# A change to a kernel

A Trainium2 kernel in raw Bass. Each change is traced through the code before it is run; then its result is given, and at the end why.

## The inputs

From the reference program:

~~~python
kernel_name = 'mk_recurrent_d2_jaxref_r4_2d5036'
~~~

The reference program's inputs, by name, type and shape:

~~~text
L0_attn_x: float32 [8, 1024, 256]
L0_attn_W: float32 [256, 768]
L0_ffn_gate_w: float32 [8, 256]
L0_ffn_wg: float32 [8, 256, 64]
L0_ffn_wu: float32 [8, 256, 64]
L0_ffn_wd: float32 [8, 64, 256]
L1_attn_W_qkv: float32 [256, 768]
L1_attn_W_out: float32 [256, 256]
L1_attn_b_out: float32 [256]
L1_ffn_attn_mask: bool [1024, 1024]
L1_ffn_Wg: float32 [256, 16]
L1_ffn_Wq: float32 [16, 256, 64]
L1_ffn_bq: float32 [16, 64]
L1_ffn_Wkv: float32 [16, 256, 128]
L1_ffn_bkv: float32 [16, 128]
L1_ffn_Wo: float32 [16, 64, 256]
L1_ffn_bo: float32 [256]
L1_ffn_ln_g: float32 [256]
L1_ffn_ln_b: float32 [256]
~~~

## The kernel

This version passes the check below. Parts that the changes do not touch are left out, as marked.

~~~python
from contextlib import ExitStack
import concourse.bass as bass
from concourse import mybir
F32 = mybir.dt.float32
F32R = mybir.dt.float32r
BF16 = mybir.dt.bfloat16
I32 = mybir.dt.int32
U32 = mybir.dt.uint32
ALU = mybir.AluOpType
ACT = mybir.ActivationFunctionType
AX_X = mybir.AxisListType.X
P = 128
# ... lines 13 to 20 left out
def program(nc, x, W, gate_w, wg, wu, wd, W_qkv, W_out, b_out, ln_g, ln_b, out):
# ... lines 22 to 35 left out
    with ExitStack() as whole:
# ... lines 37 to 44 left out
        z.before = sb("before", [P, P], BF16)
# ... lines 46 to 61 left out
        z.w2 = sb("w2", [P, z.KD, 3 * z.D])
        z.wo = sb("wo", [P, z.KD, z.D])
        z.bout = sb("bout", [P, z.D])
        z.lng = sb("lng", [P, z.D])
        z.lnb = sb("lnb", [P, z.D])
        experts(nc, z, W_qkv, W_out, b_out, ln_g, ln_b)
# ... lines 68 to 76 left out
def pipeline(eng, first, step, last, units, slots):
    for n in range(first, slots):
# ... lines 79 to 82 left out
    for n in range(units - slots, last + 1):
        step(n, n % slots, n // slots)
def mm3(nc, out, lhs, rhs, first, last, **kw):
    nc.tensor.matmul(out, lhs[0], rhs[0], start=first, stop=False, **kw)
    nc.tensor.matmul(out, lhs[0], rhs[1], start=False, stop=False, **kw)
    return nc.tensor.matmul(out, lhs[1], rhs[0], start=False, stop=last, **kw)
def first_layer(nc, z, W, gate_w, wg, wu, wd):
    KD, D, E, NK, NV = z.KD, z.D, z.E, z.NK, z.NV
    UT = 2
    UNITS = z.TILES // UT
    ROW = z.L // (UT * P)
# ... lines 94 to 96 left out
    V_LAG = ROW + 2
# ... lines 98 to 100 left out
    with ExitStack() as ctx:
# ... lines 102 to 167 left out
        at = lambda i, ahead: (i + ahead) % SLOTS
# ... lines 169 to 177 left out
        run = lambda eng, first, step, last: pipeline(eng, first, step, last, UNITS, SLOTS)
# ... lines 179 to 187 left out
        def _(sp):
            def step(n, i, r):
                m = n + 5
                if there(m):
                    if there(m, X_SLOTS):
                        sp.wait_ge(g["xn_ready"], m - X_SLOTS + 1)
                    sp.dma_start(xa[:, at(i, 5) % X_SLOTS], x_units[m]).then_inc(x_loaded[at(i, 5) % X_SLOTS], 16)
                if isinstance(m, int) and m == 1:
                    sp.dma_start(w_s[:], W.rearrange("(k p) n -> p k n", p=P)).then_inc(g["w_loaded"], 16)
                    sp.dma_start(gate_s, gate_w).then_inc(g["gate_loaded"], 16)
                if isinstance(m, int) and m == 4:
                    for k in range(KD):
                        for half, src in ((0, wg), (1, wu)):
                            sp.dma_start(z.wgu[:, k, :, half * z.DE:(half + 1) * z.DE],
                                         src[:, k * P:(k + 1) * P, :].rearrange("e p d -> p e d")).then_inc(g["moe_w_loaded"], 16)
                    for half in range(2):
                        sp.dma_start(z.wdn[half * z.DE:(half + 1) * z.DE], wd.rearrange("e d h -> d e h")).then_inc(g["moe_w_loaded"], 16)
                    sp.wait_ge(g["zeroed"], 1)
                    for e in range(E):
                        sp.dma_start(z.sorted_dram.ap()[e * z.REGION:e * z.REGION + P, :], zeros).then_inc(g["zeros_stored"], 16)
            run(sp, -5, step, UNITS - 1)
            sp.wait_ge(g["moe_w_loaded"], 16 * (2 * KD + 2))
            sp.wait_ge(g["zeros_stored"], 16 * E)
        @block.tensor
        def _(pe):
# ... lines 213 to 259 left out
            def sums(n, i, r):
                if there(n):
                    pe.wait_ge(g["xn_split"], n + 1)
                    pe.wait_ge(g["k_split"], n + 1)
                    first, last = i % ROW == 0, i % ROW == ROW - 1
                    if first and there(n, 1):
                        pe.wait_ge(g["kv_split"], r * TWO + i // ROW)
                    for t in range(UT):
                        st, en = first and t == 0, last and t == UT - 1
# ... lines 269 to 272 left out
                    if last:
# ... lines 274 to 329 left out
        def _(act):
# ... lines 331 to 395 left out
            def round_weights():
                act.wait_ge(g["w_loaded"], 16)
                for dst, src in weights:
                    if src is gate_ps:
                        act.wait_ge(g["gate_turned"], 1)
                    nc.scalar.activation(dst[:, 0], src, ACT.Copy).then_inc(g["rounded"], 1)
# ... lines 402 to 422 left out
        def _(dve):
# ... lines 424 to 553 left out
            def split_weights():
                for k, (dst, src) in enumerate(weights):
                    dve.wait_ge(g["rounded"], k + 1)
                    nc.vector.tensor_tensor(dst[:, 1], src, dst[:, 0].bitcast(F32), ALU.subtract).then_inc(g["split"], 1)
# ... lines 558 to 595 left out
            def step(n, i, r):
                late, ahead = (n - V_LAG - 1, at(i, -V_LAG - 1)), (n + 3, at(i, 3))
# ... lines 598 to 609 left out
                norm_stats(*ahead)
                meet_halves(*ahead)
# ... lines 612 to 614 left out
                square_difference(*ahead)
                cap_keys(n, i)
                variance(*ahead)
                fill_keys(n, i)
                variance_eps(*ahead)
# ... lines 620 to 630 left out
        def _(pool):
# ... lines 632 to 652 left out
                    for t in range(UT):
                        k = i % CU * UT + t
                        nc.gpsimd.indirect_dma_start(
                            out=z.sorted_dram.ap(), out_offset=bass.IndirectOffsetOnAxis(ap=row_u[:, i // CU, k:k + 1], axis=0),
                            in_=xn[:, i, t, :], in_offset=None).then_inc(scattered[i], 16)
            def step(n, i, r):
                norm_scale(n + 2, at(i, 2))
                if isinstance(n, int) and n == -1:
                    for dst, src in ((z.ones, ones_s[:, 0:2]), (z.ones_b, ones_s), (z.before, tri_s), (z.causal, causal_s),
                                     (z.ident_b, z.ident[:]), (z.slot_id, ids[:])):
                        nc.gpsimd.tensor_copy(dst[:], src).then_inc(g["cast"], 1)
                placed(n - SCATTER_LAG, at(i, -SCATTER_LAG), r if i >= SCATTER_LAG else r - 1)
                split_q(n - 1, at(i, -1))
                scatter(n - SCATTER_LAG, at(i, -SCATTER_LAG))
                split_xn(n, i)
            nc.gpsimd.memset(z.ident[:], 0.0).then_inc(g["blank"], 1)
            nc.gpsimd.memset(tri_s, 1.0).then_inc(g["blank"], 1)
            nc.gpsimd.memset(causal_s, 0.0).then_inc(g["blank"], 1)
            pool.wait_ge(g["blank"], 3)
            nc.gpsimd.affine_select(out=z.ident[:], in_=z.ident[:], compare_op=ALU.not_equal, fill=1.0, base=0,
                                    pattern=[[-1, P]], channel_multiplier=1).then_inc(g["consts"], 1)
            nc.gpsimd.affine_select(out=tri_s, in_=tri_s, compare_op=ALU.is_gt, fill=0.0, base=0,
                                    pattern=[[1, P]], channel_multiplier=-1).then_inc(g["consts"], 1)
            nc.gpsimd.affine_select(out=causal_s, in_=causal_s, compare_op=ALU.is_ge, fill=MASKED, base=0,
                                    pattern=[[-1, P]], channel_multiplier=1).then_inc(g["consts"], 1)
            nc.gpsimd.memset(ones_s, 1.0).then_inc(g["consts"], 1)
            nc.gpsimd.iota(ids[:], pattern=[[1, z.SLOTS]], base=0, channel_multiplier=0).then_inc(g["consts"], 1)
            nc.gpsimd.memset(z.neg_half[:], -0.5)
            for e in range(E):
                nc.gpsimd.memset(z.first_rank[:, :, e:e + 1], float(E - e))
                nc.gpsimd.memset(z.region0[:, e:e + 1], float(e * z.REGION + P))
                nc.gpsimd.memset(z.next_row[:, e:e + 1], float(e * z.REGION + P))
            nc.gpsimd.memset(z.place[:, z.TILES:], 0.0).then_inc(g["consts"], 1)
            nc.gpsimd.memset(zeros, 0.0).then_inc(g["zeroed"], 1)
            pool.wait_ge(g["consts"], 6)
            run(pool, -2, step, UNITS - 1 + SCATTER_LAG)
            for i in range(SLOTS):
                pool.wait_ge(scattered[i], 16 * UT * UNITS // SLOTS)
def experts(nc, z, W_qkv, W_out, b_out, ln_g, ln_b):
    KD, D, E, DE, SLOTS = z.KD, z.D, z.E, z.DE, z.SLOTS
    QUAD = 4
    PAIRS = SLOTS // 2
    ROUNDS = PAIRS // QUAD
    assert PAIRS == ROUNDS * QUAD
    with ExitStack() as ctx:
        sb, ps, sems = scope(nc, ctx)
        shift_all = sb("shift_all", [P, z.TILES, E])
        shift = sb("shift", [P, z.TILES])
        xg = sb("xg", [P, QUAD, 2, D])
        xgt = sb("xgt", [P, QUAD, KD, 2, P])
        gate = sb("gate", [P, 2, 2, DE])
        hid = sb("hid", [P, 2, 2, 2, DE])
        hidt = sb("hidt", [P, 2, 2, P], F32R)
        wdn2 = sb("wdn2", [P, 2, E, D], F32R)
        th = sb("th", [P, 2, 2, D])
        y = sb("y", [P, QUAD, 2, D])
        t_ps = ps("t_ps", [P, 2, KD, 2, P])
        gu_ps = ps("gu_ps", [P, 2, 512])
        ht_ps = ps("ht_ps", [P, 2, 512])
        y_ps = ps("y_ps", [P, 2, 2, D])
        g = sems("weights_loaded shifts_ready shift_found t_ready t_copied gu_ready gate_relu squared hid_ready ht_ready ht_rounded ht_copied y_ready "
                 "y_tanh silu_ready wdn_rounded wdn_split")
        loaded = [[ctx.enter_context(nc.semaphore(f"loaded{u}_{i}")) for i in range(QUAD)] for u in range(2)]
        stored = [ctx.enter_context(nc.semaphore(f"stored{i}")) for i in range(QUAD)]
        block = ctx.enter_context(nc.Block())
        y_rows = z.expert_dram.ap().rearrange("(n u p) d -> n p u d", u=2, p=P)
        def load(eng, n, i, u):
            first = eng.value_load(z.row_i[0:1, bass.ds(n * 2 + u, 1)], min_val=0, max_val=E * z.REGION - P)
            eng.dma_start(xg[:, i, u, :], z.sorted_dram.ap()[bass.ds(first, P), :]).then_inc(loaded[u][i], 16)
        def load_again(eng, n, i, u):
            eng.wait_ge(g["t_ready"], n + i - QUAD + 1)
            load(eng, n + i, i, u)
        def load_first(eng, u):
            for i in range(QUAD):
                load(eng, i, i, u)
            for i in range(QUAD):
                load_again(eng, QUAD, i, u)
        @block.sync
        def _(sp):
            def store(n, i):
# ... lines 733 to 742 stand in the diff
                        load_again(sp, r * QUAD + 2 * QUAD, i, 0)
                    if i == QUAD:
                        store(r * QUAD, i - 2)
# ... lines 746 to 751 stand in the diff
            for i in range(QUAD):
                sp.wait_ge(stored[i], 16 * ROUNDS)
            sp.wait_ge(g["weights_loaded"], 16 * 5)
        @block.gpsimd
        def _(pool):
            load_first(pool, 1)
            with pool.Fori(0, ROUNDS - 2) as r:
                for i in range(QUAD):
                    load_again(pool, r * QUAD + 2 * QUAD, i, 1)
        @block.tensor
        def _(pe):
            def turn(n, i, reused):
                for u in range(2):
                    pe.wait_ge(loaded[u][i], (n - i) * (16 // QUAD) + 16)
                if reused:
                    pe.wait_ge(g["t_copied"], n - 1)
                for k in range(KD):
                    for u in range(2):
                        t = nc.tensor.transpose(t_ps[:, i % 2, k, u, :], xg[:, i, u, k * P:(k + 1) * P], z.ident[:])
                t.then_inc(g["t_ready"], 1)
            def gate_up(n, i, e, reused):
                pe.wait_ge(g["t_copied"], n + 1)
                if reused:
                    pe.wait_ge(g["hid_ready"], n - 1)
                for u in range(2):
                    for k in range(KD):
                        m = nc.tensor.matmul(gu_ps[:, i % 2, u * 2 * DE:(u + 1) * 2 * DE], xgt[:, i, k, u, :],
                                             z.wgu[:, k, bass.ds(e[u], 1), :].rearrange("p a f -> p (a f)"),
                                             start=(u == 0 and k == 0), stop=(k == KD - 1), skip_group_check=True)
                m.then_inc(g["gu_ready"], 1)
            def turn_hidden(n, i, reused):
                pe.wait_ge(g["hid_ready"], n + 1)
                if reused:
                    pe.wait_ge(g["ht_copied"], n - 1)
                for u in range(2):
                    t = nc.tensor.transpose(ht_ps[:, i % 2, u * P:(u + 1) * P], hid[:, i % 2, u].rearrange("p c f -> p (c f)"), z.ident[:])
                t.then_inc(g["ht_ready"], 1)
            def down(n, i, e, reused):
                pe.wait_ge(g["ht_copied"], n + 1)
                if reused:
                    pe.wait_ge(g["silu_ready"], n - 1)
                for u in range(2):
                    for part in range(2):
                        m = nc.tensor.matmul(y_ps[:, i % 2, u, :], hidt[:, i % 2, u, :],
                                             wdn2[:, part, bass.ds(e[u], 1), :].rearrange("p a h -> p (a h)"),
                                             start=(u == 0 and part == 0), stop=(part == 1), skip_group_check=True)
                m.then_inc(g["y_ready"], 1)
            owners = [pe.alloc_register(f"owner{j}") for j in range(2 * QUAD)]
            earlier = {i: [pe.alloc_register(f"earlier{i}_{u}") for u in range(2)] for i in (2, 3)}
            def load_owners(r):
                pe.load(owners, z.owners_i[0:1, bass.ds(r * 2 * QUAD, 2 * QUAD)])
            def four_pairs(r, first, last):
                n = r * QUAD
                e = [None] * QUAD
                def expert(register):
                    return pe.snap(register, min_val=0, max_val=E - 1)
                def know(i):
                    e[i] = [expert(o) for o in owners[2 * i:2 * i + 2]]
                def up(i):
                    gate_up(n + i, i, e[i], not first or i >= 2)
                def dn(i):
                    down(n + i, i, e[i], not first or i >= 2)
                def turns(i):
                    if not last:
                        turn(n + QUAD + i, i, True)
                    turn_hidden(n + i, i, not first or i >= 2)
                def earlier_down(i):
                    if first:
                        turn(i, i, True)
                    else:
                        down(n - QUAD + i, i, [expert(o) for o in earlier[i]], True)
                know(0)
                up(0)
                earlier_down(2)
# ... lines 826 to 843 stand in the diff
                turns(3)
                if last:
                    dn(2)
                    dn(3)
            load_owners(0)
            for i in range(2):
                turn(i, i, False)
            pe.wait_ge(g["wdn_split"], 1)
            four_pairs(0, True, False)
            with pe.Fori(1, ROUNDS - 1) as r:
                four_pairs(r, False, False)
            four_pairs(ROUNDS - 1, False, True)
        @block.scalar
        def _(act):
            def copy_turned(n, i, reused):
                act.wait_ge(g["t_ready"], n + 1)
                if reused:
                    act.wait_ge(g["gu_ready"], n - QUAD + 1)
                nc.scalar.activation(xgt[:, i], t_ps[:, i % 2], ACT.Copy).then_inc(g["t_copied"], 1)
            def relu(n, i):
                act.wait_ge(g["gu_ready"], n + 1)
                o = gu_ps[:, i % 2, 0:4 * DE].rearrange("p (u f) -> p u f", u=2)
                nc.scalar.activation(gate[:, i % 2], o[:, :, 0:DE], ACT.Relu).then_inc(g["gate_relu"], 1)
            def copy_hidden(n, i):
                act.wait_ge(g["ht_ready"], n + 1)
                nc.scalar.activation(hidt[:, i % 2], ht_ps[:, i % 2, 0:2 * P].rearrange("p (u t) -> p u t", u=2), ACT.Copy).then_inc(g["ht_rounded"], 1)
            def tanh(n, i):
                act.wait_ge(g["y_ready"], n + 1)
                nc.scalar.activation(th[:, i % 2], y_ps[:, i % 2], ACT.Tanh, scale=0.5).then_inc(g["y_tanh"], 1)
            def four_pairs(n, first, last):
                def turns(i):
                    if not last:
                        copy_turned(n + QUAD + i, i, True)
                    copy_hidden(n + i, i)
                for i in range(2):
                    relu(n + i, i)
                    if first:
# ... lines 881 to 891 stand in the diff
                if last:
                    tanh(n + 2, 2)
                    tanh(n + 3, 3)
            for i in range(2):
                copy_turned(i, i, False)
            four_pairs(0, True, False)
            with act.Fori(1, ROUNDS - 1) as r:
                four_pairs(r * QUAD, False, False)
# ... lines 900 to 910 stand in the diff
            def hidden_rest(n, i):
                dve.wait_ge(g["ht_rounded"], n + 1)
                nc.vector.tensor_tensor(hidt[DE:P, i % 2], ht_ps[DE:P, i % 2, 0:2 * P].rearrange("p (u t) -> p u t", u=2),
                                        hidt[DE:P, i % 2], ALU.subtract).then_inc(g["ht_copied"], 1)
            def silu(n, i, reused):
                dve.wait_ge(g["y_tanh"], n + 1)
                if reused:
                    dve.wait_ge(stored[i], (n - i) * (16 // QUAD))
                nc.vector.scalar_tensor_tensor(y[:, i], th[:, i % 2], 1.0, y_ps[:, i % 2], ALU.add, ALU.mult).then_inc(g["silu_ready"], 1)
            def four_pairs(n, first=False, second=False, last=False):
                hidden(n, 0)
                if not first:
                    silu(n - 2, 2, not second)
# ... lines 924 to 934 stand in the diff
                if last:
                    silu(n + 2, 2, True)
                    silu(n + 3, 3, True)
            nc.vector.tensor_copy(wdn2[:, 0], z.wdn[:]).then_inc(g["wdn_rounded"], 1)
            dve.wait_ge(g["wdn_rounded"], 1)
            nc.vector.tensor_tensor(wdn2[:, 1], z.wdn[:], wdn2[:, 0], ALU.subtract).then_inc(g["wdn_split"], 1)
            nc.vector.tensor_tensor(shift_all[:], z.chosen[:], z.moved[:].unsqueeze(1).to_broadcast([P, z.TILES, E]), ALU.mult).then_inc(g["shifts_ready"], 1)
            dve.wait_ge(g["shifts_ready"], 1)
            nc.vector.tensor_reduce(shift[:], shift_all[:], AX_X, ALU.add).then_inc(g["shift_found"], 1)
            dve.wait_ge(g["shift_found"], 1)
            nc.vector.tensor_tensor(z.place[:, 0:z.TILES], z.place[:, 0:z.TILES], shift[:], ALU.subtract).then_inc(g["shift_found"], 1)
            dve.wait_ge(g["shift_found"], 2)
            four_pairs(0, first=True)
            four_pairs(QUAD, second=True)
            with dve.Fori(2, ROUNDS - 1) as r:
                four_pairs(r * QUAD)
            four_pairs(PAIRS - QUAD, last=True)
def second_layer(nc, z):
    B, KD, D = z.B, z.KD, z.D
    SCALE = float(D) ** -0.5
    assert D == 4 ** (D.bit_length() // 2)
    UT = 2
    UNITS = z.TILES // UT
    SLOTS = 4
    assert UNITS % SLOTS == 0 and UT * D <= 512
    with ExitStack() as ctx:
        sb, ps, sems = scope(nc, ctx)
        turned = sb("turned", [P, 4, KD, D])
        wqk = sb("wqk", [P, KD, D])
        wvo = sb("wvo", [P, KD, D])
        lng_half = sb("lng_half", [P, D])
        lnb_half = sb("lnb_half", [P, D])
        xin = sb("xin", [P, SLOTS, UT, D])
        moe = sb("moe", [P, SLOTS, UT, D])
        gather_u = sb("gather_u", [P, SLOTS, UT], U32)
        stats = sb("stats2", [P, SLOTS, UT, 6])
        pair = sb("pair2", [P, SLOTS, UT, 2])
        diff = sb("diff2", [P, SLOTS, UT])
        diff_sq = sb("diff_sq2", [P, SLOTS, UT])
        neg_mean = sb("neg_mean", [P, SLOTS, UT])
        var = sb("var2", [P, SLOTS, UT])
        var_eps = sb("var_eps2", [P, SLOTS, 2, UT])
        inv_var = sb("inv_var", [P, SLOTS, UT])
        var_n = sb("var_n", [P, SLOTS, UT])
        rstd = sb("rstd2", [P, SLOTS, 2, UT])
        shift = sb("shift2", [P, SLOTS, UT])
        xn = sb("xn2nd", [P, SLOTS, UT, D])
        xt = sb("xt", [P, 2, KD, UT * P])
        qt = sb("qt", [P, 2, KD, UT * P])
        vo = sb("vo", [P, 2, UT, D])
        ntop = sb("ntop", [P, SLOTS, UT])
        pr = sb("pr", [P, 2, UT, P])
        total = sb("total", [P, SLOTS, UT])
        total_eps = sb("total_eps", [P, SLOTS, UT])
        inv = sb("inv", [P, SLOTS, UT])
        prt = sb("prt", [P, 2, UT, P])
        zg = sb("zg", [P, SLOTS, UT, D])
        th = sb("th2", [P, SLOTS, UT, D])
        att = sb("att", [P, SLOTS, UT, D])
        t_ps = ps("t2_ps", [P, KD, UT * P])
        q_ps = ps("q_ps", [P, KD, UT * P])
        v_ps = ps("v_ps", [P, UT, D])
        s_ps = ps("s_ps", [P, 4, P])
        pt_ps = ps("pt_ps", [P, 4, P])
        a_ps = ps("a_ps", [P, UT, D])
        g = sems("index_ready moe_scaled x1_ready stats_done halves_met diff_squared var_found eps_added inv_var_ready "
                 "var_scaled var_ready mean_ready rstd_ready shift_ready xn_ready t_ready t_copied q_ready q_copied "
                 "v_ready v_copied s_ready top_ready p_ready pt_ready pt_copied att_ready z_scaled z_ready "
                 "z_tanh gate_ready total_based inv_ready att_scaled gated out_ready "
                 "halved turned_ready turned_copied folded_ready folded_copied")
        per_slot = lambda name: [ctx.enter_context(nc.semaphore(f"{name}{i}")) for i in range(SLOTS)]
        x_loaded, moe_loaded, out_stored = per_slot("x_loaded"), per_slot("moe_loaded"), per_slot("out_stored")
        block = ctx.enter_context(nc.Block())
        x_units = z.x.rearrange("b (n u p) d -> (b n) p u d", u=UT, p=P)
        out_units = z.out.rearrange("b (n u p) d -> (b n) p u d", u=UT, p=P)
        tiles = lambda n: z.res[:, bass.ds(UT * n, UT), :]
        def there(n, least=0):
            return not isinstance(n, int) or least <= n < UNITS
        run = lambda eng, first, step, last: pipeline(eng, first, step, last, UNITS, SLOTS)
        at = lambda i, ahead: (i + ahead) % SLOTS
        turns = lambda n, i, k: (n - i) * (k // SLOTS)
        @block.sync
        def _(sp):
            def load(n, i):
                if there(n):
                    if there(n, SLOTS):
                        sp.wait_ge(g["x1_ready"], n - SLOTS + 1)
                    sp.dma_start(xin[:, i], x_units[n]).then_inc(x_loaded[i], 16)
            def store(n, i):
                if there(n):
                    sp.wait_ge(g["out_ready"], n + 1)
                    sp.dma_start(out_units[n], att[:, i]).then_inc(out_stored[i], 16)
# ... lines 1027 to 1029 left out
            run(sp, -4, step, UNITS + 1)
            for i in range(SLOTS):
                sp.wait_ge(out_stored[i], 16 * UNITS // SLOTS)
        @block.tensor
        def _(pe):
# ... lines 1035 to 1096 left out
            for o, src in ((t_ps, z.w2[:, :, 0:D]), (q_ps, z.w2[:, :, D:2 * D]), (v_ps, z.w2[:, :, 2 * D:3 * D]), (a_ps, z.wo[:, :, :])):
                for k in range(KD):
                    for j in range(KD):
                        m = nc.tensor.transpose(o[:, k, j * P:(j + 1) * P], src[:, j, k * P:(k + 1) * P], z.ident[:])
# ... lines 1101 to 1111 left out
        def _(act):
# ... lines 1113 to 1143 left out
            def tanh(n, i):
                if there(n):
                    act.wait_ge(g["z_ready"], n + 1)
                    nc.scalar.activation(th[:, i], zg[:, i], ACT.Tanh).then_inc(g["z_tanh"], 1)
# ... lines 1148 to 1153 left out
            def step(n, i, _):
# ... lines 1155 to 1160 left out
                tanh(n, i)
# ... lines 1162 to 1164 left out
            for f, (dst, o) in enumerate(((wqk, t_ps), (wvo, v_ps))):
                act.wait_ge(g["folded_ready"], f + 1)
                nc.scalar.activation(dst[:], o[:], ACT.Copy, scale=-SCALE if dst is wqk else 1.0).then_inc(g["folded_copied"], 1)
            run(act, -2, step, UNITS)
        @block.vector
        def _(dve):
# ... lines 1171 to 1176 left out
            def scale_rows(n, i):
                if there(n):
                    dve.wait_ge(moe_loaded[i], turns(n, i, 16 * UT) + 16 * UT)
                    nc.vector.tensor_tensor(moe[:, i], moe[:, i], tiles(n), ALU.mult).then_inc(g["moe_scaled"], 1)
            def add_rows(n, i):
                if there(n):
                    dve.wait_ge(x_loaded[i], turns(n, i, 16) + 16)
# ... lines 1184 to 1241 left out
            def attend(n, i, t):
                if there(n):
                    if t == 0:
                        dve.wait_ge(g["inv_ready"], n + 1)
                        dve.wait_ge(g["att_ready"], n + 1)
                        if there(n, SLOTS):
                            dve.wait_ge(out_stored[i], turns(n, i, 16))
                    nc.vector.scalar_tensor_tensor(att[:, i, t, :], a_ps[:, t, :], inv[:, i, t:t + 1], z.bout[:], ALU.mult, ALU.add).then_inc(g["att_scaled"], 1)
# ... lines 1250 to 1254 left out
            def step(n, i, _):
                back, next_one, ahead = (n - 1, at(i, -1)), (n + 2, at(i, 2)), (n + 3, at(i, 3))
                begin = isinstance(n, int) and n == -2
                if not begin:
                    scale_rows(*ahead)
# ... lines 1260 to 1264 left out
                if begin:
                    scale_rows(*ahead)
                add_rows(*ahead)
                invert_divisor(*back)
                scale_gate(n + 1, at(i, 1))
                norm_stats(*ahead)
                maximum(n, i)
                meet_halves(*ahead)
                attend(*back, 0)
                square_difference(*ahead)
                attend(*back, 1)
                variance(*ahead)
                gate_rows(*back)
                variance_eps(*ahead)
            for n in range(SLOTS):
                index(n, n)
            nc.vector.tensor_scalar(lng_half[:], z.lng[:], 0.5, None, ALU.mult).then_inc(g["halved"], 1)
            nc.vector.tensor_scalar(lnb_half[:], z.lnb[:], 0.5, None, ALU.mult).then_inc(g["halved"], 1)
# ... lines 1283 to 1336 left out
~~~

## The check

Each version is built for the chip and then run in the instruction-level simulator with its race detector on. The run must end, and the outputs must be finite and agree with the reference within bounds. A version can fail by a data race, a semaphore race, a deadlock, NaN or inf, wrong values, a read of memory that it has not written, or a refusal by the build. The simulator fills memory that was never written with NaN and refuses most reads of bytes that still belong to an earlier tile.

## Change 1, to the kernel above

~~~diff
--- before.py
+++ after.py
@@ -733,10 +733,6 @@
                 sp.wait_ge(g["silu_ready"], n + i + 1)
                 sp.dma_start(y_rows[n + i], y[:, i]).then_inc(stored[i], 16)
             load_first(sp, 0)
-            for dst, src in ((z.w2, W_qkv), (z.wo, W_out)):
-                sp.dma_start(dst[:], src.rearrange("(k p) n -> p k n", p=P)).then_inc(g["weights_loaded"], 16)
-            for dst, src in ((z.bout, b_out), (z.lng, ln_g), (z.lnb, ln_b)):
-                sp.dma_start(dst[:], src.partition_broadcast(P)).then_inc(g["weights_loaded"], 16)
             with sp.Fori(0, ROUNDS - 2) as r:
                 for i in range(QUAD + 1):
                     if i < QUAD:
@@ -746,6 +742,10 @@
                         store(r * QUAD, i - 1)
                     elif i >= 2:
                         store(r * QUAD, i - 2)
+            for dst, src in ((z.w2, W_qkv), (z.wo, W_out)):
+                sp.dma_start(dst[:], src.rearrange("(k p) n -> p k n", p=P)).then_inc(g["weights_loaded"], 16)
+            for dst, src in ((z.bout, b_out), (z.lng, ln_g), (z.lnb, ln_b)):
+                sp.dma_start(dst[:], src.partition_broadcast(P)).then_inc(g["weights_loaded"], 16)
             for n in range(PAIRS - 2 * QUAD, PAIRS, QUAD):
                 for i in range(QUAD):
                     store(n, i)
@@ -826,18 +826,25 @@
                 know(1)
                 up(1)
                 earlier_down(3)
-                turns(0)
-                know(2)
-                up(2)
-                know(3)
-                if not last:
+                if last:
+                    know(2)
+                    up(2)
+                    turns(0)
+                    know(3)
+                    up(3)
+                    turns(1)
+                    dn(0)
+                else:
+                    turns(0)
+                    know(2)
+                    up(2)
+                    know(3)
                     for i in earlier:
                         for u in range(2):
                             pe.reg_mov(earlier[i][u], e[i][u])
-                turns(1)
-                dn(0)
-                up(3)
-                if not last:
+                    turns(1)
+                    dn(0)
+                    up(3)
                     load_owners(r + 1)
                 turns(2)
                 dn(1)
@@ -881,11 +888,18 @@
                         copy_turned(i + 2, i + 2, False)
                     else:
                         tanh(n + i - 2, i + 2)
-                turns(0)
-                relu(n + 2, 2)
-                turns(1)
-                tanh(n, 0)
-                relu(n + 3, 3)
+                if last:
+                    relu(n + 2, 2)
+                    turns(0)
+                    relu(n + 3, 3)
+                    turns(1)
+                    tanh(n, 0)
+                else:
+                    turns(0)
+                    relu(n + 2, 2)
+                    turns(1)
+                    tanh(n, 0)
+                    relu(n + 3, 3)
                 turns(2)
                 tanh(n + 1, 1)
                 turns(3)
@@ -900,11 +914,13 @@
             four_pairs(PAIRS - QUAD, False, True)
         @block.vector
         def _(dve):
-            def hidden(n, i):
+            def hidden(n, i, ahead=False):
                 dve.wait_ge(g["gate_relu"], n + 1)
                 o = gu_ps[:, i % 2, 0:4 * DE].rearrange("p (u f) -> p u f", u=2)
                 nc.vector.scalar_tensor_tensor(gate[:, i % 2], o[:, :, 0:DE], 0.0, gate[:, i % 2], ALU.max, ALU.mult).then_inc(g["squared"], 1)
                 dve.wait_ge(g["squared"], n + 1)
+                if ahead:
+                    dve.wait_ge(g["ht_ready"], n - 1)
                 twice = [P, 2, 2, DE]
                 nc.vector.tensor_tensor(hid[:, i % 2], o[:, :, DE:2 * DE].unsqueeze(2).to_broadcast(twice),
                                         gate[:, i % 2].unsqueeze(2).to_broadcast(twice), ALU.mult).then_inc(g["hid_ready"], 1)
@@ -924,11 +940,18 @@
                 hidden(n + 1, 1)
                 if not first:
                     silu(n - 1, 3, not second)
-                hidden_rest(n, 0)
-                hidden(n + 2, 2)
-                hidden_rest(n + 1, 1)
-                silu(n, 0, not first)
-                hidden(n + 3, 3)
+                if last:
+                    hidden(n + 2, 2, True)
+                    hidden_rest(n, 0)
+                    hidden(n + 3, 3, True)
+                    hidden_rest(n + 1, 1)
+                    silu(n, 0, True)
+                else:
+                    hidden_rest(n, 0)
+                    hidden(n + 2, 2)
+                    hidden_rest(n + 1, 1)
+                    silu(n, 0, not first)
+                    hidden(n + 3, 3)
                 hidden_rest(n + 2, 2)
                 silu(n + 1, 1, not first)
                 hidden_rest(n + 3, 3)
~~~

### Trace

1. The hunks, in order.
- SP: the five weight DMAs (`z.w2`, `z.wo`, `z.bout`, `z.lng`, `z.lnb`, semaphore `weights_loaded`) move from before `sp.Fori(0, ROUNDS - 2)` to after it, ahead of the final stores.
- PE: the last round issues up(2) before turns(0) and up(3) before turns(1). This touches `gu_ps`, `ht_ps`, `hid`, `xgt` and the owner registers. Other rounds get an `else` branch.
- ACT: in the last round relu(n+2) precedes turns(0) and relu(n+3) precedes turns(1) and tanh(n). It touches `gate`, `gu_ps`, `hidt`.
- DVE: `hidden` gains `ahead`, a wait on `ht_ready` at `n - 1`.
- DVE: the last round runs hidden(n+2) and hidden(n+3) ahead of the matching `hidden_rest`.

2. Weight DMAs. Does anything read those five tensors sooner than they now arrive? They are allocated just before `experts(...)`, and no PE, ACT, DVE or Pool line in `experts` names them. The first printed readers are in `second_layer`. SP still ends with `sp.wait_ge(g["weights_loaded"], 16 * 5)`: five increments of 16 make 80, and only the full total is waited for, so a mixed partial count cannot satisfy it. The DMAs are issued before that wait, and they themselves wait for nothing, so they do not hold the final `store` calls after them on a semaphore. The destinations overlap no buffer of `experts`, having their own allocations in `whole`. Nothing here is lost.

3. Non-last rounds. Is the `else` branch the old order? PE old: turns(0), know(2), up(2), know(3), reg_mov, turns(1), dn(0), up(3), load_owners. New: the same. ACT `else`: turns(0), relu(n+2), turns(1), tanh(n), relu(n+3), the same. DVE `else` is also the same, with `ahead` False. Only the last round needs tracing.

4. Last round, n = PAIRS-4. For concreteness, take n = 60 (PAIRS = 64 as an example). Sequences:
- PE: up60, down58, up61, down59, up62, th60, up63, th61, down60, th62, down61, th63, down62, down63 (th is `turn_hidden`; `turn` is skipped as `last`).
- ACT: relu60, tanh58, relu61, tanh59, relu62, copy60, relu63, copy61, tanh60, copy62, tanh61, copy63, tanh62, tanh63.
- DVE: hidden60, silu58, hidden61, silu59, hidden62, rest60, hidden63, rest61, silu60, rest62, silu61, rest63, silu62, silu63.

5. `gu_ps` bank 0 at up62. May PE overwrite while pair 60 is still read? up62 waits `hid_ready >= n - 1` with n = 62, so 61, meaning hidden60 is finished. That instruction follows `squared` 61, which follows relu60's `gate_relu` 61. Both readers are done. up63 waits `hid_ready >= 62`, hidden61 done, the same for bank 1. `t_copied >= 63` and `>= 64` come from the preceding round, whose ACT `turns` copied through 63. Each `gu_ps` index is 512 fp32, one 2 KiB bank, so the `start` of one pair cannot clear the other's bits.

6. `gate`. relu62 writes `gate[:, 0]`, which hidden60's second instruction reads. relu62 waits `gu_ready >= 63`, posted by up62, which waited for `hid_ready` 61. Ordered. relu63 writes `gate[:, 1]` behind `gu_ready` 64 and thus `hid_ready` 62. DVE's in-place first instruction of hidden62 waits `gate_relu` 63.

7. `hid`, the real suspicion. Formerly rest60 preceded hidden62 and carried, through `ht_rounded` 61, the fact that th60 had read `hid[:, 0]`. Now hidden62 comes first. What orders its write after th60's read? `if ahead: dve.wait_ge(g["ht_ready"], n - 1)` with n = 62 gives 61. `ht_ready` is incremented once per pair by the second transpose, and the tensor-engine page of the Trainium skill says matmuls complete in program order, so 61 means th60 is complete. The wait stands before the only write of `hid`. For hidden63 it is 62, th61 complete. An off-by-one check: `ht_ready` 60 would be th59 only; 61 is the value used. Correct.

8. `ht_ps`. th60 waits `ht_copied >= 59` (rest58) and th61 waits 60 (rest59), both from the preceding round. th62 waits 61, rest60, which follows copy60 through `ht_rounded`; th63 waits 62, rest61. No writer meets a reader in a bank. ACT's copy61 and DVE's rest60 touch different `i % 2` banks; so do relu63 and hidden62.

9. `hidt`. copy60 writes `hidt[:, 0]`, last read by down58. It waits `ht_ready` 61, posted by th60, issued after down58 on PE; in-order completion closes it. copy61 stands likewise behind down59. copy62 needs down60 finished: th62 comes after down60 in the new order. copy63 needs down61, which precedes th63.

10. `y_ps`, `th`, `y`. down60 waits `silu_ready >= 59`, silu58; it writes index 0. tanh60 waits `y_ready` 61, which includes that wait, so `th[:, 0]` is free. down61, 62 and 63 wait 60, 61 and 62. silu60 waits `stored[0]` at 60 * 4 = 240 = 16 * 15, the fifteen earlier rounds' stores, which SP issues through store(56, 0) without needing any later silu: its earlier queue entries need no silu result past 59, the `t_ready` waits of `load_again` need only turns of earlier rounds, and the moved DMAs have no wait. Good.

11. Does the new order close a cycle? Walk it.
- up60 needs `hid_ready` 59, down58 needs `ht_copied` 59, up61 needs 60, down59 needs `ht_copied` 60: all from the preceding round.
- relu60 leads to hidden60 (`hid_ready` 61), then up62. silu58 and silu59 follow down58 and down59 through tanh58 and tanh59.
- hidden62 needs relu62, which needs only up62, and then `ht_ready` 61 from th60, which needs `hid_ready` 61, already there. DVE does not wait on its own later work.
- copy60 runs, then relu63 once up63 has run (needs `hid_ready` 62 from hidden61, before hidden62). rest60 gets `ht_rounded` 61.
- hidden63 needs relu63, then `ht_ready` 62 from th61, which needs `hid_ready` 62 and `ht_copied` 60. Present.
- copy61, rest61; down60 needs `ht_copied` 61; tanh60, silu60. th62 needs `hid_ready` 63 and `ht_copied` 61; copy62, rest62. down61 needs `ht_copied` 62 and `silu_ready` 60. tanh61, silu61; th63, copy63, rest63; down62 needs `silu_ready` 61, down63 needs 62. It drains.

12. Registers. In the last round know(2) and know(3) still read `owners` loaded by the preceding round's `load_owners(r + 1)`; no reload follows, and the `earlier` registers hold pairs 58 and 59 for the two earlier downs. The snapped values number the same as before.

13. Semaphore use. The new wait is on `ht_ready`, incremented by PE alone, in order; the threshold is a Python integer because `PAIRS - QUAD` is passed. No clear is involved. Operands of all moved instructions are unchanged, so no new legality matter arises.

14. Weighing. No fault followed from any hunk. The riskiest new access is hidden62's write of `hid[:, 0]` ahead of rest60; `dve.wait_ge(g["ht_ready"], n - 1)` orders it after the transposes that read it. The forecast is that the version runs to its end with correct values.

Verdict before the run: it passes the check (chance of passing: 95 in 100).

### Result

The version passed the check.

## Why change 1 passed

A near version failed with a data race:

~~~text
RaceCondition: Single-core race (core 0)
WRITE(hid) without proper synchronization with prior op READ(hid) which is PE instruction #2383, but this WRITE is only synchronized with PE instructions through #2382.
Prior Instruction I-5883 :  PE Matmult wait:S[ht_copied]>=31 out=[dt.float32@ht_ps_set:[[1024, 128], [1, 128]]] in=[dt.float32@ident_set:[[128, 128], [1, 128]], dt.float32@hid_set:[[512, 128], [1, 128]]] start_tensor_calc=True stop_tensor_calc=True is_transpose=True tile_size=(128, 128) tile_position=(0, 0) 
[cut]
~~~

From that version to this one:

~~~diff
--- before.py
+++ after.py
@@ -915,9 +915,11 @@
         @block.vector
         def _(dve):
-            def hidden(n, i):
+            def hidden(n, i, ahead=False):
                 dve.wait_ge(g["gate_relu"], n + 1)
                 o = gu_ps[:, i % 2, 0:4 * DE].rearrange("p (u f) -> p u f", u=2)
                 nc.vector.scalar_tensor_tensor(gate[:, i % 2], o[:, :, 0:DE], 0.0, gate[:, i % 2], ALU.max, ALU.mult).then_inc(g["squared"], 1)
                 dve.wait_ge(g["squared"], n + 1)
+                if ahead:
+                    dve.wait_ge(g["ht_ready"], n - 1)
                 twice = [P, 2, 2, DE]
                 nc.vector.tensor_tensor(hid[:, i % 2], o[:, :, DE:2 * DE].unsqueeze(2).to_broadcast(twice),
@@ -940,7 +942,7 @@
                     silu(n - 1, 3, not second)
                 if last:
-                    hidden(n + 2, 2)
+                    hidden(n + 2, 2, True)
                     hidden_rest(n, 0)
-                    hidden(n + 3, 3)
+                    hidden(n + 3, 3, True)
                     hidden_rest(n + 1, 1)
                     silu(n, 0, True)
~~~

The change moves hidden(n + 2) ahead of hidden_rest(n) in the last round. `hid` has two slots (`i % 2`), so pair n + 2 overwrites the slot that turn_hidden(n) transposes. In the old order `hidden_rest` waited for `ht_rounded`, which follows `ht_ready`, so DVE already knew that the PE read was done. The new order loses that, and `gate_relu` does not replace it: PE issues up(2) before turns(0), so relu(n + 2) can finish while the transposes are pending.

The line that keeps it right is `dve.wait_ge(g["ht_ready"], n - 1)`. For hidden(n + 2) it asks for n + 1, which the last transpose of pair n posts.

The near version lacks only this wait. Its message names WRITE(hid) against a PE transpose reading `hid`, with the write synchronized one PE instruction short. That transpose waits for `ht_copied` >= 31, and turn_hidden waits for n - 1, so it is pair 32. The write is likely hidden(34), since the message does not name it.

The deciding rule comes from the code and the message: a write into a reused slot whose last reader is on another engine must be ordered after that read, here by a wait. That matmuls complete in order, so that one increment covers both transposes, is from the Trainium skill's TensorE page.

On a chip. No chip run of this version is shown, and a pass in the simulator leaves that open.

The trace in hindsight. The forecast was right. Step 7 decided it: it named the lost `ht_rounded` cover and recounted `ht_ready` as 61 for pair 62 in an example with 64 pairs. The near version's message confirms that this wait is needed. It points at pair 32; if that is the first pair of the last round, there are 36 pairs, and the trace's 64 was labelled an example, so the relations stand. The pass settles, for the simulator, the drain walked in step 11 and the slot checks of steps 5 to 10. Step 2 rested on printed readers only, with parts of the second layer left out.

To carry over. When work on a double-buffered slot is moved ahead of an instruction on the same engine, list what that instruction's waits had proved about the slot's reader on another engine, and check that a remaining or added wait reaches the last read.
